# A change to a kernel

A Trainium2 kernel in raw Bass. Each change is traced through the code before it is run; then its result is given, and at the end why.

## The inputs

The reference program's inputs, by name, type and shape:

~~~text
x: float32 [4, 128, 1024]
ctx_2048: float32 [4, 2048, 1024]
mask_BxSxS2_ff0: float32 [4, 128, 2048]
L0_xattn_Wq: float32 [1024, 1024]
L0_xattn_bq: float32 [1024]
L0_xattn_Wk: float32 [1024, 1024]
L0_xattn_bk: float32 [1024]
L0_xattn_Wv: float32 [1024, 1024]
L0_xattn_bv: float32 [1024]
L0_attn_Wq: float32 [1024, 1024]
L0_attn_Wk: float32 [1024, 1024]
L0_attn_Wv: float32 [1024, 1024]
L0_attn_Wo: float32 [1024, 1024]
L0_attn_rms_w: float32 [1024]
L0_ffn_w_gate: float32 [4096, 1024]
L0_ffn_w_up: float32 [4096, 1024]
L0_ffn_w_down: float32 [1024, 4096]
L0_ffn_ln_weight: float32 [4096]
~~~

## The kernel

This version passes the check below. Parts that the changes do not touch are left out, as marked.

~~~python
import math
from contextlib import ExitStack
import numpy as np
import concourse.bass as bass
from concourse import mybir
ALU = mybir.AluOpType
ACT = mybir.ActivationFunctionType
F32 = mybir.dt.float32
F32R = mybir.dt.float32r
BF16 = mybir.dt.bfloat16
I16 = mybir.dt.int16
AX = mybir.AxisListType
P = 128
NB = 4
T = NB * P
E = 1024
EB = E // P
KL = 2048
KO = KL - P
KC = 4
KN = KO // KC
VT = KO // P
I = 4096
IC = I // 512
IB = I // P
NH = 16
HD = E // NH
R = 4
VR = 5
NA = 24
NK = NB * KC * 4
NC = 32
# ... lines 33 to 38 stand in the diff
    with es:
        base = (nc.sbuf_base + 31) // 32 * 32
        def at(name, kib, shape, dt):
            return nc.alloc_sbuf_tensor_at(name, shape, dt, offset=base + int(kib * KIB))
        x = at("x", 0, [P, NB, E], F32)
        raw = at("raw", 16, [P, R, 1024], F32)
        hi = at("hi", 32, [P, R, 1024], F32R)
        lo = at("lo", 48, [P, R, 1024], F32R)
        xh = at("xh", 64, [P, EB, T], F32R)
        xl = at("xl", 80, [P, EB, T], F32R)
        absw = at("absw", 96, [P, 2, 2048], F32)
        stage = at("stage", 116, [P, 2, E], F32)
# ... lines 51 to 53 left out
        vnew = at("vnew", 180, [P, NB, E], F32)
        sc = at("sc", 64, [P, 2, KL], F32)
        msk = at("msk", 80, [P, KL], F32)
        pT = at("pT", 88, [P, 16, P], F32)
        vring = at("vring", 96, [P, VR, E], F32)
# ... lines 59 to 65 stand in the diff
        rot1 = at("rot1", 200, [P, T], F32)
        tern = at("tern", 32, [P, 2, 2, EB, 512], BF16)
# ... lines 68 to 72 left out
        hid = at("hid", 108, [P, 2, 512], F32)
# ... lines 74 to 93 left out
        stats = small("stats", [P, NB, 2, 6])
        mv = small("mv", [P, NB, 2])
        rstd = small("rstd", [P, NB])
# ... lines 97 to 102 left out
        absacc = small("absacc", [P, 48])
# ... lines 104 to 112 left out
        hss = small("hss", [P, NB, IC])
# ... lines 114 to 116 left out
        junk = at("junk", at_small[0] / KIB, [P, 512], BF16)
        assert base + at_small[0] + 1024 <= nc.sbuf_usable_end, (base + at_small[0] + 1024, nc.sbuf_usable_end)
# ... lines 119 to 133 stand in the diff
        hi_done = sem("hi_done")
        lo_done = sem("lo_done")
        unit_used = sem("unit_used")
        abs_done = sem("abs_done")
        ln_var = sem("ln_var")
        ln_rstd = sem("ln_rstd")
# ... lines 140 to 142 left out
        trh_done = sem("trh_done")
        trl_done = sem("trl_done")
# ... lines 145 to 156 left out
        v_used = sem("v_used")
        pv_done = sem("pv_done")
        x_added = sem("x_added")
# ... lines 160 to 164 left out
        a_evac = sem("a_evac")
        o_done = sem("o_done")
# ... lines 167 to 180 left out
        hsq_done = sem("hsq_done")
        hid_done = sem("hid_done")
# ... lines 183 to 186 left out
        hqT_act = sem("hqT_act")
        hqT_dve = sem("hqT_dve")
# ... lines 189 to 260 stand in the diff
                    o = 32 * (h ^ 1)
                    sp.dma_start(qsw[32 * h:32 * h + 32, s, :], qraw[o:o + 32, s, :]).then_inc(swap_landed[s], 16)
            with sp.Fori(0, 4) as i:
# ... lines 264 to 274 stand in the diff
            for n in range(R):
                sp.wait_ge(lo_done, GC + NC - R + 1 + n)
                sp.dma_start(raw[:, n, :], wf[n]).then_inc(raw_landed[n], 16)
            with sp.Fori(0, NF // R - 1) as i:
                for k in range(R):
                    sp.wait_ge(w16_done, i * R + (k + 1))
                    sp.dma_start(raw[:, k, :], wf[i * R + (R + k)]).then_inc(raw_landed[k], 16)
            for b in range(NB):
                sp.wait_ge(fin, 2 * b + 2)
                sp.dma_start(out[b], x[:, b, :]).then_inc(out_landed, 16)
            sp.wait_ge(out_landed, 16 * NB)
        @block.gpsimd
        def _(pool):
            count = [0]
            powers = [0]
            def link(ins):
                count[0] += 1
                ins.then_inc(pchain, 1)
                pool.wait_ge(pchain, count[0])
            nc.gpsimd.memset(ones[:], 1.0).then_inc(prep, 1)
            link(nc.gpsimd.memset(mhalf[:], -0.5))
            def inv_sqrt(v, scale, eps, o):
                if powers[0]:
                    pool.wait_ge(ln_rstd, powers[0])
# ... lines 299 to 350 stand in the diff
                    act.wait_ge(back_done, j - 1)
                if bias is None:
                    nc.scalar.copy(blk[:, j % 2, :], bank(g % 2)).then_inc(blk_out, 1)
# ... lines 354 to 365 stand in the diff
                                     accum_out=rsum[:, b:b + 1]).then_inc(exp_done, 1)
            def take_probs(b):
                for m in (0, 2):
                    act.wait_ge(pt_done, 4 * b + m + 1)
                    if b > 0:
                        act.wait_ge(pv_done, b)
                    nc.scalar.copy(pT[:, 4 * m:4 * m + 4, :].rearrange("p c t -> p (c t)"),
# ... lines 373 to 403 stand in the diff
                    if 2 * b + h > 0:
# ... lines 405 to 450 stand in the diff
            gate_chunk(IC // 2 - 1, 0, False)
            gate_chunk(IC // 2 - 1, 1, True)
            for b in range(NB):
                for m in (0, 2):
                    act.wait_ge(hqT_mm, 4 * b + m + 1)
                    nc.scalar.copy(hqT[:, 8 * m:8 * m + 8, b * P:(b + 1) * P],
# ... lines 457 to 463 stand in the diff
            def link(ins):
                count[0] += 1
                ins.then_inc(chain, 1)
                dve.wait_ge(chain, count[0])
# ... lines 468 to 503 stand in the diff
                    if b > 0:
                        take_half_lo(2 * (n - 1))
# ... lines 506 to 515 stand in the diff
                    g = i * R + k
                    dve.wait_ge(projh_done, g + 1)
                    nc.vector.scalar_tensor_tensor(qkl[:, g, :], bank(k % 2), bxs[:, bass.ds(g, 1)], qkh[:, g, :],
                                                   ALU.add, ALU.subtract).then_inc(proj_free, 1)
                    split_lo(g + R, k)
            def take_back(j, dst, add):
                dve.wait_ge(back_done, j + 1)
                src = bank(4 + j % 2).rearrange("p (b f) -> p b f", b=NB)
                if add is None:
                    nc.vector.tensor_copy(dst, src).then_inc(back_free, 1)
# ... lines 526 to 532 stand in the diff
            take_back(7, vnew[:, :, 7 * P:8 * P], None)
            def take_scores(b, c):
                if c < 0:
                    dve.wait_ge(s_done, b + 1)
                else:
                    dve.wait_ge(unit_used, R + NA + 16 * b + 4 * (c + 1))
# ... lines 539 to 542 left out
                src = bank(4, P) if c < 0 else bank(c, KN)
# ... lines 544 to 549 left out
            def take_probs(b):
                for m in (1, 3):
                    dve.wait_ge(pt_done, 4 * b + m + 1)
                    if b > 0:
                        dve.wait_ge(pv_done, b)
                    nc.vector.tensor_copy(pT[:, 4 * m:4 * m + 4, :].rearrange("p c t -> p (c t)"),
                                          bank(4 + m % 2)).then_inc(pt_dve, 1)
                dve.wait_ge(exp_done, b + 1)
                nc.vector.reciprocal(rinv[:, b:b + 1], rsum[:, b:b + 1]).then_inc(rinv_done, 1)
                dve.wait_ge(rinv_done, b + 1)
            def add_attention(b):
                dve.wait_ge(pv_done, b + 1)
                for h in range(2):
# ... lines 563 to 573 stand in the diff
                        take_scores(b, n // 4)
                row_max(b)
# ... lines 576 to 588 stand in the diff
                    j = i * R + k
                    split_lo(j + (GC + R), k)
# ... lines 591 to 594 left out
                    nc.vector.tensor_tensor(rot1[:].rearrange(rows, b=NB), qraw[:, k % 2, :].rearrange(rows, b=NB),
                                            cosT[:].unsqueeze(1).broadcast_to(table), ALU.mult).then_inc(rot_mul, 1)
                    dve.wait_ge(swap_landed[k % 2], i * 128 + 64 * (k // 2 + 1))
                    sw = qsw[:, k % 2, :].rearrange(rows, b=NB)
                    nc.vector.tensor_tensor(sw, sw, sinT[:].unsqueeze(1).broadcast_to(table),
                                            ALU.mult).then_inc(rot_mul, 1)
                    dve.wait_ge(rot_mul, i * 8 + (2 * k + 2))
                    nc.vector.tensor_tensor(qkT[:, j, :], rot1[:], qsw[:, k % 2, :], ALU.add).then_inc(rot_done, 1)
            for j in range(16, 24):
                split_lo(GC + R + j, j % R)
                if j > 16:
                    take_back(8 + j - 17, vtok[:, :, (j - 17) * P:(j - 16) * P], None)
            take_back(15, vtok[:, :, 7 * P:8 * P], None)
# ... lines 608 to 618 stand in the diff
                    cols = slice(512 * h, 512 * h + 512)
                    ins = nc.vector.scalar_tensor_tensor(stage[:, n % 2, cols], bank(6 + h), rstd[:, b:b + 1],
# ... lines 621 to 632 stand in the diff
                if j > 24:
                    xs = x[:, :, (j - 25) * P:(j - 24) * P]
# ... lines 635 to 637 left out
            dve.wait_ge(abs_done, 48)
            acc = absacc[:, 0:32].rearrange("p (c m u) -> p m c u", m=2, u=2)
            link(nc.vector.tensor_reduce(tot[:, 0:1], acc[:, 0], AX.XY, ALU.add))
            link(nc.vector.tensor_reduce(tot[:, 1:2], acc[:, 1], AX.XY, ALU.add))
            nc.vector.tensor_reduce(tot[:, 2:3], absacc[:, 32:48], AX.X, ALU.add).then_inc(mean_mm, 1)
            dve.wait_ge(mean_mm, 2)
# ... lines 644 to 652 stand in the diff
            link(nc.vector.tensor_scalar(amax[:], amax[:], 1e-5, None, ALU.max))
            link(nc.vector.reciprocal(s127[:], amax[:]))
            link(nc.vector.tensor_scalar(s127[:], s127[:], 127.0, None, ALU.mult))
            for b in range(NB):
                link(nc.vector.tensor_scalar(xq16[:, b, :], xn3[:, b, :], s127[:, b:b + 1], 127.0,
                                             ALU.mult, ALU.min))
# ... lines 659 to 676 left out
            def hidden_chunk(i, c2, last):
                dve.wait_ge(hid_done, i * 8 + (4 * c2 + 4))
                for b in range(NB):
# ... lines 680 to 691 left out
                    cols = bass.ds(i * 1024 + 512 * c2, 512)
# ... lines 693 to 697 left out
            with dve.Fori(0, IC // 2 - 1) as i:
                for c2 in range(2):
                    hidden_chunk(i, c2, False)
            hidden_chunk(IC // 2 - 1, 0, False)
            hidden_chunk(IC // 2 - 1, 1, True)
            dve.wait_ge(hsq_done, 2 + 4 * IC)
# ... lines 704 to 710 stand in the diff
            link(nc.vector.scalar_tensor_tensor(hsc[:], s127[:], 127.0, rstd[:], ALU.mult, ALU.mult))
            link(nc.vector.tensor_scalar(yscale[:], amax[:], 1.0 / 127.0, wmean[:, 2:3], ALU.mult, ALU.mult))
            dve.wait_ge(gu_done, 4 * IC)
            for b in range(NB):
                if b >= 2:
                    dve.wait_ge(hqT_mm, 4 * (b - 1))
                link(nc.vector.tensor_scalar(hq16[:], hw[:, b, :], hsc[:, b:b + 1], 127.0, ALU.mult, ALU.min))
# ... lines 718 to 726 left out
            for b in range(NB):
                for h in range(2):
                    dve.wait_ge(y_done, 2 * b + h + 1)
                    xs = x[:, b, 512 * h:512 * h + 512]
                    nc.vector.scalar_tensor_tensor(xs, bank(2 * b + h), yscale[:, b:b + 1], xs,
                                                   ALU.mult, ALU.add).then_inc(fin, 1)
        @block.tensor
        def _(pe):
            pe.sem_inc(unit_used, R)
            def three(o, wh, wl_, mh, ml, first, last):
# ... lines 737 to 743 stand in the diff
                    if m >= 2:
# ... lines 745 to 751 stand in the diff
                pe.wait_ge(lo_done, g + 1)
                pe.wait_ge(free, count)
                for c in range(EB):
                    w = slice(c * P, (c + 1) * P)
                    ins = three(bank(k % 2), hi[:, k, w], lo[:, k, w], xh[:, c, :], xl[:, c, :], c == 0, c == EB - 1)
                ins.then_inc(unit_used, 1)
                return ins
# ... lines 759 to 802 left out
            def values(b):
                pe.wait_ge(exp_done, b + 1)
                pe.wait_ge(s_evac, min(5 * (b + 1) + 1, 5 * NB))
                for m in range(4):
                    if m >= 2:
                        pe.wait_ge(pt_act if m % 2 == 0 else pt_dve, 2 * b + 1)
                    for c in range(4):
                        t = 4 * m + c
                        ins = nc.tensor.transpose(ps[:, 4 + m % 2, c * P:(c + 1) * P],
                                                  sc[:, b % 2, t * P:(t + 1) * P], ident[:])
                    ins.then_inc(pt_done, 1)
                pe.wait_ge(pt_act, 2 * b + 2)
                pe.wait_ge(pt_dve, 2 * b + 2)
# ... lines 816 to 827 stand in the diff
            pe.wait_ge(back_free, 8)
# ... lines 829 to 852 left out
            def attend_scores(b):
                t = slice(b * P, (b + 1) * P)
                for q in range(4):
                    if b > 0:
                        pe.wait_ge(a_evac, 4 * (b - 1) + q + 1)
                    for j in range(4):
                        h = head(q, j)
                        r = slice(HD * (h % 2), HD * (h % 2) + HD)
                        ins = nc.tensor.matmul(ps[:, 2 + q, j * P:(j + 1) * P], qkT[r, EB + h // 2, t],
                                               qkT[r, h // 2, t], start=True, stop=True)
                    ins.then_inc(a_done, 1)
            def attend_values(b):
                pe.wait_ge(a_evac, 4 * b + 4)
                if b > 0:
                    pe.wait_ge(staged, 2 * NB + b)
                for q in range(4):
# ... lines 869 to 884 stand in the diff
                if j > 24:
# ... lines 886 to 889 left out
            nc.tensor.matmul(ps[:, 7, 0:3], ones[:], tot[:, 0:3], start=True, stop=True).then_inc(mean_mm, 1)
            for b in range(NB):
                pe.wait_ge(xq_done, b + 1)
                for c in range(EB):
                    ins = nc.tensor.transpose(bank(b).bitcast(BF16)[:, c * P:(c + 1) * P],
# ... lines 895 to 948 left out
    return rot_cos, rot_sin, decay.reshape(P, 4, 512), np.eye(P, dtype=np.float32)
# ... lines 950 to 953 left out
    ctx = a["ctx_2048"]
# ... lines 955 to 957 left out
    kt = ctx[:, :KO, :].reshape(NB, KC, KN, 4, 2, P).transpose(0, 1, 3, 5, 4, 2).reshape(NK, P, 2 * KN)
# ... lines 959 to 984 left out
~~~

## The check

Each version is built for the chip and then run in the instruction-level simulator with its race detector on. The run must end, and the outputs must be finite and agree with the reference within bounds. A version can fail by a data race, a semaphore race, a deadlock, NaN or inf, wrong values, a read of memory that it has not written, or a refusal by the build. The simulator fills memory that was never written with NaN and refuses most reads of bytes that still belong to an earlier tile.

## Change 1, to the kernel above

~~~diff
--- before.py
+++ after.py
@@ -33,6 +33,20 @@
 GC = NA + NK
 NF = 96
 NGU = 64
+def ring_plan():
+    order = [("k", n) for n in range(16 + R)]
+    for b in range(1, NB):
+        order += [("k", 16 * b + n) for n in range(R, 16 + R) if 16 * b + n < NK]
+        order += [("v", VT * (b - 1) + t) for t in range(VT)]
+    order += [("v", VT * (NB - 1) + t) for t in range(VT)]
+    slots = R + VR
+    place = {unit: (n % slots, n // slots) for n, unit in enumerate(order)}
+    return order, place
+ORDER, PLACE = ring_plan()
+RA = NA // R
+RC = RA + len(ORDER) // (R + VR) + 1
+assert len(ORDER) % (R + VR) >= R
+RF = RC + NC // R
 KIB = 1024
 def build(nc, x_in, mask, wx, bx, kt, ctx, wl, wf, lnw, rmsw, rot_cos, rot_sin, decay, ident_in, out):
     es = ExitStack()
@@ -59,7 +73,7 @@
         qkT = at("qkT", 124, [P, 2 * EB, T], F32)
         vtok = at("vtok", 156, [P, NB, E], F32)
         dmask = at("dmask", 172, [P, 4, 512], F32)
-        asb = at("asb", 180, [P, 4, 512], F32)
+        asb = at("asb", 180, [P, 2, 4, 512], F32)
         qraw = at("qraw", 188, [P, 2, T], F32)
         qsw = at("qsw", 192, [P, 2, T], F32)
         wrms = at("wrms", 112, [P, E], F32)
@@ -119,15 +133,17 @@
         ps = es.enter_context(nc.psum_tensor("ps", [P, 8, 512], F32))
         def bank(n, cols=512):
             return ps[:, n, 0:cols]
+        def ring(s):
+            return raw[:, s, :] if s < R else vring[:, s - R, :]
         def sem(name):
             return es.enter_context(nc.semaphore(name))
-        x_landed = sem("x_landed")
+        x_landed = [sem(f"x_landed{b}") for b in range(NB)]
         const_landed = sem("const_landed")
         lconst_landed = sem("lconst_landed")
         lnb_landed = sem("lnb_landed")
         raw_landed = [sem(f"raw_landed{s}") for s in range(R)]
         abs_landed = [sem(f"abs_landed{s}") for s in range(2)]
-        v_landed = [sem(f"v_landed{s}") for s in range(VR)]
+        vring_landed = [sem(f"vring_landed{s}") for s in range(VR)]
         mask_landed = sem("mask_landed")
         swap_landed = [sem(f"swap_landed{s}") for s in range(2)]
         out_landed = sem("out_landed")
@@ -189,72 +205,65 @@
         down_used = sem("down_used")
         y_done = sem("y_done")
         fin = sem("fin")
+        def landed(eng, unit):
+            s, n = PLACE[unit]
+            eng.wait_ge(raw_landed[s] if s < R else vring_landed[s - R], 16 * ((RA if s < R else 0) + n + 1))
+            return ring(s)
         block = es.enter_context(nc.Block())
         @block.sync
         def _(sp):
             for b in range(NB):
-                sp.dma_start(x[:, b, :], x_in[b]).then_inc(x_landed, 16)
+                sp.dma_start(x[:, b, :], x_in[b]).then_inc(x_landed[b], 16)
             sp.dma_start(ident[:], ident_in).then_inc(const_landed, 16)
             sp.dma_start(bxs[:], bx).then_inc(const_landed, 16)
             def load_unit(g, s, src, cols=1024):
                 if not (isinstance(g, int) and g < R):
                     sp.wait_ge(lo_done, g - (R - 1))
                 sp.dma_start(raw[:, s, 0:cols], src).then_inc(raw_landed[s], 16)
-            def load_abs(n, s):
-                if not (isinstance(n, int) and n < 2):
-                    sp.wait_ge(abs_done, n - 1)
-                sp.dma_start(absw[:, s, :].rearrange("p (u c) -> p u c", u=2),
-                             wf[bass.ds(2 * n, 2)].rearrange("u p c -> p u c")).then_inc(abs_landed[s], 16)
             for g in range(R):
                 load_unit(g, g, wx[g])
-            for n in range(2):
-                load_abs(n, n)
             with sp.Fori(0, NA // R - 1) as i:
                 for k in range(R):
                     load_unit(i * R + (R + k), k, wx[i * R + (R + k)])
-                    load_abs(i * R + (2 + k), k % 2)
             def load_mask(b):
                 if b == 0:
                     sp.wait_ge(unit_used, R + NA)
                 else:
                     sp.wait_ge(s_evac, 5 * b)
                 sp.dma_start(msk[:], mask[b]).then_inc(mask_landed, 16)
-            def load_keys(b, units):
-                for n in units:
-                    g = NA + 16 * b + n
-                    load_unit(g, n % R, kt[16 * b + n], 2 * KN)
-                    if b == 0 and n < 2:
-                        load_abs(NA - 2 + n, n)
-            def load_values(b):
-                for t in range(VT):
-                    if t == 3 and b + 2 < NB:
-                        load_mask(b + 2)
-                    n = VT * b + t
-                    if n == 0:
-                        sp.wait_ge(abs_done, NA)
-                    if n >= VR:
-                        sp.wait_ge(v_used, n - VR + 1)
-                    sp.dma_start(vring[:, t % VR, :], ctx[b, t * P:(t + 1) * P, :]).then_inc(v_landed[t % VR], 16)
-            load_keys(0, range(R))
-            load_mask(0)
-            load_keys(0, range(R, 16))
-            load_keys(1, range(R))
-            load_mask(1)
-            for b in range(1, NB):
-                load_keys(b, range(R, 16))
-                if b + 1 < NB:
-                    load_keys(b + 1, range(R))
-                load_values(b - 1)
+            for n, unit in enumerate(ORDER):
+                kind, u = unit
+                slot, _ = PLACE[unit]
+                if n < R:
+                    sp.wait_ge(lo_done, NA - R + n + 1)
+                elif n < R + VR:
+                    sp.wait_ge(abs_done, NA)
+                else:
+                    before, v = ORDER[n - R - VR]
+                    if before == "k":
+                        sp.wait_ge(lo_done, NA + v + 1)
+                    else:
+                        sp.wait_ge(v_used, v + 1)
+                if kind == "k":
+                    dst, src = ring(slot)[:, 0:2 * KN], kt[u]
+                else:
+                    dst, src = ring(slot), ctx[u // VT, (u % VT) * P:(u % VT + 1) * P, :]
+                sp.dma_start(dst, src).then_inc(raw_landed[slot] if slot < R else vring_landed[slot - R], 16)
+                if unit in (("k", 3), ("k", 19), ("v", 2), ("v", VT + 2)):
+                    load_mask({("k", 3): 0, ("k", 19): 1, ("v", 2): 2, ("v", VT + 2): 3}[unit])
+            last = {PLACE[unit][0]: unit for unit in ORDER}
             for j in range(R):
-                load_unit(GC + j, j, wl[j])
-            load_values(NB - 1)
+                kind, v = last[j]
+                sp.wait_ge(*((lo_done, NA + v + 1) if kind == "k" else (v_used, v + 1)))
+                sp.dma_start(raw[:, j, :], wl[j]).then_inc(raw_landed[j], 16)
             sp.wait_ge(pv_done, NB)
             sp.dma_start(dmask[:], decay).then_inc(lconst_landed, 16)
             sp.dma_start(cosT[:], rot_cos).then_inc(lconst_landed, 16)
             sp.dma_start(sinT[:], rot_sin).then_inc(lconst_landed, 16)
             sp.dma_start(wrms[:], rmsw.partition_broadcast(P)).then_inc(lconst_landed, 16)
             for n in range(2):
-                load_abs(NA + n, n)
+                sp.dma_start(absw[:, n, :].rearrange("p (u c) -> p u c", u=2),
+                             wf[2 * (NA + n):2 * (NA + n) + 2].rearrange("u p c -> p u c")).then_inc(abs_landed[n], 16)
             def swap_halves(j, s):
                 sp.wait_ge(rot_raw, j + 3)
                 for h in range(4):
@@ -264,11 +273,8 @@
                 for k in range(R):
                     load_unit(i * R + (GC + R + k), k, wl[i * R + (R + k)])
                     swap_halves(i * R + k, k % 2)
-                    load_abs(i * R + (NA + 2 + k), k % 2)
             for j in range(16, 28):
                 load_unit(GC + R + j, j % R, wl[R + j])
-                if j < 22:
-                    load_abs(NA + 2 + j, j % 2)
             sp.wait_ge(a_evac, 16)
             sp.wait_ge(o_done, NB)
             sp.dma_start(lnb[:], lnw.partition_broadcast(P)).then_inc(lnb_landed, 16)
@@ -299,52 +305,60 @@
                 powers[0] += 1
                 link(nc.gpsimd.tensor_scalar(vpe[:, 0:v.shape[1]], v, scale, eps, ALU.mult, ALU.add))
                 nc.gpsimd.tensor_tensor(o, vpe[:, 0:v.shape[1]], mhalf[:, 0:v.shape[1]], ALU.pow).then_inc(ln_rstd, 1)
-            for which in range(2):
-                pool.wait_ge(ln_var, which + 1)
-                inv_sqrt(mv[:, :, 1], 1.0, 1e-5, rstd[:])
+            for n in range(2 * NB):
+                pool.wait_ge(ln_var, n + 1)
+                inv_sqrt(mv[:, n % NB, 1:2], 1.0, 1e-5, rstd[:, n % NB:n % NB + 1])
             for b in range(NB):
                 pool.wait_ge(sq_done, 2 * b + 2)
                 link(nc.gpsimd.tensor_tensor(ssq[:, b, 0:1], ssq[:, b, 0:1], ssq[:, b, 1:2], ALU.add))
                 inv_sqrt(ssq[:, b, 0:1], 1.0 / E, 1e-5, rstd[:, b:b + 1])
-            pool.wait_ge(ln_var, 3)
-            inv_sqrt(mv[:, :, 1], 1.0, 1e-5, rstd[:])
+            for b in range(NB):
+                pool.wait_ge(ln_var, 2 * NB + b + 1)
+                inv_sqrt(mv[:, b, 1:2], 1.0, 1e-5, rstd[:, b:b + 1])
             pool.wait_ge(hstat, 1)
             inv_sqrt(hsum[:], 1.0 / I, 1e-6, rstd[:])
         @block.scalar
         def _(act):
-            def split_hi(g, s, cols=1024):
-                rounds = g // R if isinstance(g, int) else None
-                act.wait_ge(raw_landed[s], 16 * (rounds + 1))
-                act.wait_ge(unit_used, g + 1)
-                nc.scalar.copy(hi[:, s, 0:cols], raw[:, s, 0:cols]).then_inc(hi_done, 1)
-            def split_hi_loop(i, first, k):
-                act.wait_ge(raw_landed[k], i * 16 + 16 * (first // R + 1))
+            def split_hi(i, first, k, rounds):
+                act.wait_ge(raw_landed[k], i * 16 + 16 * (rounds + 1))
                 act.wait_ge(unit_used, i * R + (first + k + 1))
                 nc.scalar.copy(hi[:, k, :], raw[:, k, :]).then_inc(hi_done, 1)
-            def sum_abs(n, s, landed, dst):
-                act.wait_ge(abs_landed[s], landed)
+            def split_hi_keys(u):
+                src = landed(act, ("k", u))
+                act.wait_ge(unit_used, NA + u + 1)
+                nc.scalar.copy(hi[:, u % R, 0:2 * KN], src[:, 0:2 * KN]).then_inc(hi_done, 1)
+            def load_abs(n, s):
+                act.wait_ge(abs_done, n - 1)
+                act.dma_start(absw[:, s, :].rearrange("p (u c) -> p u c", u=2),
+                              wf[bass.ds(2 * n, 2)].rearrange("u p c -> p u c")).then_inc(abs_landed[s], 16)
+            def sum_abs(n, s, count, dst):
+                act.wait_ge(abs_landed[s], count)
                 nc.scalar.activation(absw[:, s, :], absw[:, s, :], ACT.Abs, accum_out=dst).then_inc(abs_done, 1)
-            def take_half(m, src=None):
+            def take_half(m, first_bank=2):
                 act.wait_ge(tr_done, m + 1)
                 n, h = m // 2, m % 2
                 b = n % NB
                 nc.scalar.copy(xh[:, 4 * h:4 * h + 4, b * P:(b + 1) * P],
-                               bank(2 + m % 2).rearrange("p (c t) -> p c t", c=4)).then_inc(trh_done, 1)
+                               bank(first_bank + m % 2).rearrange("p (c t) -> p c t", c=4)).then_inc(trh_done, 1)
             act.sem_inc(rot_raw, 2)
             act.sem_inc(hsq_done, 2)
-            for g in range(R):
-                split_hi(g, g)
+            for k in range(R):
+                split_hi(0, 0, k, 0)
+            for n in range(2):
+                act.dma_start(absw[:, n, :].rearrange("p (u c) -> p u c", u=2),
+                              wf[2 * n:2 * n + 2].rearrange("u p c -> p u c")).then_inc(abs_landed[n], 16)
             for m in range(8):
                 take_half(m)
             act.wait_ge(const_landed, 32)
             with act.Fori(0, 4) as i:
                 for k in range(R):
                     g = i * R + k
+                    sum_abs(g, k % 2, (i * 2 + (k // 2 + 1)) * 16, absacc[:, bass.ds(g, 1)])
                     act.wait_ge(unit_used, g + (R + 1))
                     nc.scalar.activation(qkh[:, g, :], bank(k % 2), ACT.Identity,
                                          bias=bxs[:, bass.ds(g, 1)]).then_inc(projh_done, 1)
-                    split_hi_loop(i, R, k)
-                    sum_abs(g, k % 2, (i * 2 + (k // 2 + 1)) * 16, absacc[:, bass.ds(g, 1)])
+                    split_hi(i, R, k, 1)
+                    load_abs(g + 2, k % 2)
             def block_out(j, g, used, bias):
                 act.wait_ge(unit_used, used)
                 if j >= 2:
@@ -354,12 +368,14 @@
                 else:
                     nc.scalar.activation(blk[:, j % 2, :], bank(g % 2), ACT.Identity, bias=bias).then_inc(blk_out, 1)
             for g in range(16, NA):
+                sum_abs(g, g % 2, 16 * (g // 2 + 1), absacc[:, g:g + 1])
                 block_out(g - 16, g, R + g + 1, bxs[:, g:g + 1])
                 if g + R < NA:
-                    split_hi(g + R, g % R)
+                    split_hi(0, g + R - g % R, g % R, (g + R) // R)
                 else:
-                    split_hi(g + R, g % R, 2 * KN)
-                sum_abs(g, g % 2, 16 * (g // 2 + 1), absacc[:, g:g + 1])
+                    split_hi_keys(g + R - NA)
+                if g + 2 < NA:
+                    load_abs(g + 2, g % 2)
             def exp_row(b):
                 act.wait_ge(max_done, b + 1)
                 nc.scalar.activation(sc[:, b % 2, :], sc[:, b % 2, :], ACT.Exp, bias=negmax[:, b:b + 1],
@@ -373,31 +389,33 @@
                                    bank(4 + m % 2)).then_inc(pt_act, 1)
             for b in range(NB):
                 for n in range(16):
-                    g = NA + 16 * b + n + R
-                    if g < GC:
-                        split_hi(g, g % R, 2 * KN)
+                    if 16 * b + n + R < NK:
+                        split_hi_keys(16 * b + n + R)
                     if b > 0 and n == 1:
                         exp_row(b - 1)
                 if b > 0:
                     take_probs(b - 1)
             exp_row(NB - 1)
+            take_probs(NB - 1)
             for j in range(R):
-                split_hi(GC + j, j)
-            take_probs(NB - 1)
+                split_hi(0, GC, j, RC)
             for m in range(8, 16):
                 take_half(m)
             with act.Fori(0, 4) as i:
                 for k in range(R):
                     j = i * R + k
+                    sum_abs(j, k % 2, (i * 2 + (k // 2 + 1 + NA // 2)) * 16, absacc[:, bass.ds(j + NA, 1)])
                     act.wait_ge(unit_used, j + (GC + R + 1))
                     act.wait_ge(rot_done, j + 1)
                     nc.scalar.copy(qraw[:, k % 2, :], bank(k % 2)).then_inc(rot_raw, 1)
-                    split_hi_loop(i, GC + R, k)
-                    sum_abs(j, k % 2, (i * 2 + (k // 2 + 1 + NA // 2)) * 16, absacc[:, bass.ds(j + NA, 1)])
+                    split_hi(i, GC + R, k, RC + 1)
+                    load_abs(j + (NA + 2), k % 2)
             for j in range(16, 24):
+                sum_abs(NA + j, j % 2, 16 * ((NA + j) // 2 + 1), absacc[:, NA + j:NA + j + 1])
                 block_out(8 + j - 16, NA + j, R + GC + j + 1, None)
-                split_hi(GC + R + j, j % R)
-                sum_abs(NA + j, j % 2, 16 * ((NA + j) // 2 + 1), absacc[:, NA + j:NA + j + 1])
+                split_hi(0, GC + R + j - j % R, j % R, RC + 1 + j // R)
+                if j < 22:
+                    load_abs(NA + 2 + j, j % 2)
             for b in range(NB):
                 for h in range(2):
                     act.wait_ge(o_done, b + 1)
@@ -405,46 +423,50 @@
                         act.wait_ge(sq_done, 2 * b + h)
                     nc.scalar.activation(junk[:], bank(6 + h), ACT.Square,
                                          accum_out=ssq[:, b, h:h + 1]).then_inc(sq_done, 1)
-                take_half(16 + 2 * b)
-                take_half(17 + 2 * b)
+                take_half(16 + 2 * b, 0)
+                take_half(17 + 2 * b, 0)
             for j in range(24, NC):
                 block_out(16 + j - 24, NA + j, R + GC + j + 1, None)
                 if j + R < NC:
-                    split_hi(GC + R + j, j % R)
+                    split_hi(0, GC + R + j - j % R, j % R, RC + 1 + j // R)
             def to_int(n, s, landed, col, waited):
                 act.wait_ge(raw_landed[s], landed)
                 if waited is not None:
                     act.wait_ge(tern_done, waited)
                 nc.scalar.activation(w16[:, s, :], raw[:, s, :], ACT.Copy,
                                      scale=wscale[:, col:col + 1]).then_inc(w16_done, 1)
-            R0 = (GC + NC) // R
             act.wait_ge(scales, 1)
             for n in range(8):
-                to_int(n, n % R, 16 * (R0 + n // R + 1), n // 4, n - 3 if n >= 4 else None)
+                to_int(n, n % R, 16 * (RF + n // R + 1), n // 4, n - 3 if n >= 4 else None)
             for b in range(NB):
                 act.wait_ge(xqT_mm, b + 1)
                 if b % 2 == 0:
                     nc.scalar.copy(xqT[:, :, b * P:(b + 1) * P],
                                    bank(b).bitcast(BF16).rearrange("p (c t) -> p c t", c=EB)).then_inc(xqT_done, 1)
             act.wait_ge(scales, 2)
+            def square(i, c2, b):
+                q = i * 8 + (4 * c2 + b)
+                act.wait_ge(hid_done, q + 5)
+                act.wait_ge(hsq_done, q + 2)
+                nc.scalar.activation(junk[:], hid[:, b % 2, :], ACT.Square,
+                                     accum_out=hss[:, b, bass.ds(i * 2 + c2, 1)]).then_inc(hsq_done, 1)
             def gate_chunk(i, c2, last):
                 for b in range(NB):
                     q = i * 8 + (4 * c2 + b)
+                    if not last:
+                        for k in range(2):
+                            u = 2 * b + k
+                            n = i * 16 + (8 * (c2 + 1) + u)
+                            to_int(n, u % R, i * 64 + 16 * (RF + (8 * (c2 + 1) + u) // R + 1), u // 4, n - 3)
+                    else:
+                        to_int(NGU + b, b, 16 * (RF + NGU // R + 1), 2, NGU + b - 3)
                     act.wait_ge(gu_done, q + 1)
                     act.wait_ge(hid_done, q + 3)
                     nc.scalar.activation(silu[:, b % 2, :], bank(2 * b), ACT.Silu,
                                          scale=scg[:, b:b + 1]).then_inc(silu_done, 1)
-                    if not last:
-                        for k in range(2):
-                            u = 2 * b + k
-                            n = i * 16 + (8 * (c2 + 1) + u)
-                            to_int(n, u % R, i * 64 + 16 * (R0 + (8 * (c2 + 1) + u) // R + 1), u // 4, n - 3)
-                    else:
-                        to_int(NGU + b, b, 16 * (R0 + NGU // R + 1), 2, NGU + b - 3)
-                    act.wait_ge(hid_done, q + 5)
-                    act.wait_ge(hsq_done, q + 2)
-                    nc.scalar.activation(junk[:], hid[:, b % 2, :], ACT.Square,
-                                         accum_out=hss[:, b, bass.ds(i * 2 + c2, 1)]).then_inc(hsq_done, 1)
+                    if b > 0:
+                        square(i, c2, b - 1)
+                square(i, c2, NB - 1)
             with act.Fori(0, IC // 2 - 1) as i:
                 for c2 in range(2):
                     gate_chunk(i, c2, False)
@@ -457,7 +479,7 @@
                                    bank(4 * (b % 2) + m).bitcast(BF16).rearrange("p (c t) -> p c t", c=8))\
                         .then_inc(hqT_act, 1)
             for n in range(NGU + 4, NF):
-                to_int(n, n % R, 16 * (R0 + n // R + 1), 2, n - 3)
+                to_int(n, n % R, 16 * (RF + n // R + 1), 2, n - 3)
         @block.vector
         def _(dve):
             count = [0]
@@ -468,36 +490,35 @@
             dve.sem_inc(proj_free, 2)
             dve.sem_inc(rot_done, 2)
             dve.sem_inc(hid_done, 4)
+            def split_lo_keys(u):
+                dve.wait_ge(hi_done, NA + u + 1)
+                nc.vector.tensor_tensor(lo[:, u % R, 0:2 * KN], ring(PLACE["k", u][0])[:, 0:2 * KN],
+                                        hi[:, u % R, 0:2 * KN], ALU.subtract).then_inc(lo_done, 1)
             def split_lo(g, s, cols=1024):
                 dve.wait_ge(hi_done, g + 1)
                 nc.vector.tensor_tensor(lo[:, s, 0:cols], raw[:, s, 0:cols], hi[:, s, 0:cols],
                                         ALU.subtract).then_inc(lo_done, 1)
-            def layer_stats(which):
-                for b in range(NB):
-                    if which == 0:
-                        dve.wait_ge(x_landed, 16 * NB)
-                    for h in range(2):
-                        ins = nc.vector.bn_stats(stats[:, b, h, :], x[:, b, 512 * h:512 * h + 512])
+            def layer_stats(b):
+                for h in range(2):
+                    ins = nc.vector.bn_stats(stats[:, b, h, :], x[:, b, 512 * h:512 * h + 512])
                 link(ins)
-                for b in range(NB):
-                    ins = nc.vector.bn_aggr(mv[:, b, :], stats[:, b, :, :].rearrange("p h s -> p (h s)"))
-                ins.then_inc(ln_var, 1)
+                nc.vector.bn_aggr(mv[:, b, :], stats[:, b, :, :].rearrange("p h s -> p (h s)")).then_inc(ln_var, 1)
             def normalise(dst, b):
                 return nc.vector.tensor_scalar(dst, x[:, b, :], mv[:, b, 0:1], rstd[:, b:b + 1],
                                                ALU.subtract, ALU.mult)
-            def take_half_lo(m):
+            def take_half_lo(m, first_bank=2):
                 dve.wait_ge(trh_done, m + 1)
                 n, h = m // 2, m % 2
                 b = n % NB
                 dst = slice(4 * h, 4 * h + 4)
                 nc.vector.tensor_tensor(xl[:, dst, b * P:(b + 1) * P],
-                                        bank(2 + m % 2).rearrange("p (c t) -> p c t", c=4),
+                                        bank(first_bank + m % 2).rearrange("p (c t) -> p c t", c=4),
                                         xh[:, dst, b * P:(b + 1) * P], ALU.subtract).then_inc(trl_done, 1)
             def norm_stage(first, rstd_at):
-                dve.wait_ge(ln_rstd, rstd_at)
                 for b in range(NB + 1):
                     n = first + b
                     if b < NB:
+                        dve.wait_ge(ln_rstd, rstd_at + b + 1)
                         if n >= 2:
                             dve.wait_ge(tr_done, 2 * n - 2)
                         normalise(stage[:, n % 2, :], b).then_inc(staged, 1)
@@ -506,10 +527,12 @@
                         take_half_lo(2 * (n - 1) + 1)
             dve.wait_ge(const_landed, 32)
             nc.vector.tensor_copy(identb[:], ident[:]).then_inc(prep, 1)
-            layer_stats(0)
+            for b in range(NB):
+                dve.wait_ge(x_landed[b], 16)
+                layer_stats(b)
+            norm_stage(0, 0)
             for g in range(R):
                 split_lo(g, g)
-            norm_stage(0, 1)
             dve.wait_ge(const_landed, 32)
             with dve.Fori(0, 4) as i:
                 for k in range(R):
@@ -526,7 +549,10 @@
                 else:
                     nc.vector.tensor_tensor(dst, src, add, ALU.add).then_inc(back_free, 1)
             for g in range(16, NA):
-                split_lo(g + R, g % R, 1024 if g + R < NA else 2 * KN)
+                if g + R < NA:
+                    split_lo(g + R, g % R)
+                else:
+                    split_lo_keys(g + R - NA)
                 j = g - 16
                 if j > 0:
                     take_back(j - 1, vnew[:, :, (j - 1) * P:j * P], None)
@@ -563,11 +589,12 @@
                     xs = x[:, b, 512 * h:512 * h + 512]
                     nc.vector.scalar_tensor_tensor(xs, bank(6 + h), rinv[:, b:b + 1], xs,
                                                    ALU.mult, ALU.add).then_inc(x_added, 1)
+                dve.wait_ge(x_added, 2 * b + 2)
+                layer_stats(b)
             for b in range(NB):
                 for n in range(16):
-                    g = NA + 16 * b + n + R
-                    if g < GC:
-                        split_lo(g, g % R, 2 * KN)
+                    if 16 * b + n + R < NK:
+                        split_lo_keys(16 * b + n + R)
                     if n == 0:
                         take_scores(b, -1)
                     if n % 4 == 3:
@@ -576,13 +603,11 @@
                 if b > 0:
                     take_probs(b - 1)
                     add_attention(b - 1)
+            take_probs(NB - 1)
+            add_attention(NB - 1)
+            norm_stage(NB, NB)
             for j in range(R):
                 split_lo(GC + j, j)
-            take_probs(NB - 1)
-            add_attention(NB - 1)
-            dve.wait_ge(x_added, 2 * NB)
-            layer_stats(1)
-            norm_stage(NB, 2)
             dve.wait_ge(lconst_landed, 64)
             with dve.Fori(0, 4) as i:
                 for k in range(R):
@@ -608,11 +633,11 @@
             def take_decayed(b):
                 for q in range(4):
                     dve.wait_ge(a_done, 4 * b + q + 1)
-                    if b > 0:
-                        dve.wait_ge(o_done, b)
-                    nc.vector.tensor_tensor(asb[:, q, :], bank(2 + q), dmask[:, q, :], ALU.mult).then_inc(a_evac, 1)
+                    if b > 1:
+                        dve.wait_ge(o_done, b - 1)
+                    nc.vector.tensor_tensor(asb[:, b % 2, q, :], bank(2 + q), dmask[:, q, :], ALU.mult).then_inc(a_evac, 1)
             def norm_output(b):
-                dve.wait_ge(ln_rstd, 3 + b)
+                dve.wait_ge(ln_rstd, 2 * NB + b + 1)
                 n = 2 * NB + b
                 dve.wait_ge(tr_done, 2 * n - 2)
                 for h in range(2):
@@ -621,12 +646,13 @@
                                                          wrms[:, cols], ALU.mult, ALU.mult)
                 ins.then_inc(staged, 1)
             take_decayed(0)
+            take_decayed(1)
             for b in range(NB):
                 norm_output(b)
-                take_half_lo(16 + 2 * b)
-                take_half_lo(17 + 2 * b)
-                if b + 1 < NB:
-                    take_decayed(b + 1)
+                if b + 2 < NB:
+                    take_decayed(b + 2)
+                take_half_lo(16 + 2 * b, 0)
+                take_half_lo(17 + 2 * b, 0)
             for j in range(24, NC):
                 if j + R < NC:
                     split_lo(GC + R + j, j % R)
@@ -644,9 +670,10 @@
             link(nc.vector.tensor_scalar(wmean[:, 0:3], ps[:, 7, 0:3], 1.0 / (I * E), 1e-5, ALU.mult, ALU.max))
             nc.vector.reciprocal(wscale[:, 0:3], wmean[:, 0:3]).then_inc(scales, 1)
             dve.wait_ge(back_free, 24)
-            layer_stats(2)
-            dve.wait_ge(ln_rstd, 3 + NB)
-            for b in range(NB):
+            for b in range(NB):
+                layer_stats(b)
+            for b in range(NB):
+                dve.wait_ge(ln_rstd, 3 * NB + b + 1)
                 link(normalise(xn3[:, b, :], b))
                 link(nc.vector.tensor_reduce(amax[:, b:b + 1], xn3[:, b, :], AX.X, ALU.max,
                                              apply_absolute_value=True))
@@ -704,7 +731,7 @@
             nc.vector.tensor_reduce(hsum[:], hss[:], AX.X, ALU.add).then_inc(hstat, 1)
             dve.wait_ge(hstat, 1)
             link(nc.vector.tensor_reduce(amax[:], hmax[:], AX.X, ALU.max))
-            dve.wait_ge(ln_rstd, 4 + NB)
+            dve.wait_ge(ln_rstd, 4 * NB + 1)
             link(nc.vector.tensor_tensor(amax[:], amax[:], rstd[:], ALU.mult))
             link(nc.vector.tensor_scalar(amax[:], amax[:], 1e-5, None, ALU.max))
             link(nc.vector.reciprocal(s127[:], amax[:]))
@@ -737,7 +764,7 @@
                 nc.tensor.matmul(o, wh, mh, start=first, stop=False)
                 nc.tensor.matmul(o, wh, ml, start=False, stop=False)
                 return nc.tensor.matmul(o, wl_, mh, start=False, stop=last)
-            def transpose_tile(n):
+            def transpose_tile(n, first_bank=2):
                 pe.wait_ge(staged, n + 1)
                 for h in range(2):
                     m = 2 * n + h
@@ -745,7 +772,7 @@
                         pe.wait_ge(trl_done, m - 1)
                     for c in range(4):
                         f = (4 * h + c) * P
-                        ins = nc.tensor.transpose(ps[:, 2 + m % 2, c * P:(c + 1) * P], stage[:, n % 2, f:f + P],
+                        ins = nc.tensor.transpose(ps[:, first_bank + m % 2, c * P:(c + 1) * P], stage[:, n % 2, f:f + P],
                                                   ident[:])
                     ins.then_inc(tr_done, 1)
             def project(g, k, free, count):
@@ -816,12 +843,9 @@
                 if b > 0:
                     pe.wait_ge(x_added, 2 * b)
                 for t in range(16):
-                    if t < VT:
-                        pe.wait_ge(v_landed[t % VR], 16 * (3 * b + t // VR + 1))
+                    rhs = landed(pe, ("v", VT * b + t)) if t < VT else vnew[:, b, :]
                     for h in range(2):
-                        cols = slice(512 * h, 512 * h + 512)
-                        rhs = vring[:, t % VR, cols] if t < VT else vnew[:, b, cols]
-                        ins = nc.tensor.matmul(bank(6 + h), pT[:, t, :], rhs, start=(t == 0), stop=(t == 15))
+                        ins = nc.tensor.matmul(bank(6 + h), pT[:, t, :], rhs[:, 512 * h:512 * h + 512], start=(t == 0), stop=(t == 15))
                     if t < VT:
                         ins.then_inc(v_used, 1)
                 ins.then_inc(pv_done, 1)
@@ -869,16 +893,16 @@
                     for j in range(4):
                         h = head(q, j)
                         ins = nc.tensor.matmul(ps[:, 6 + h // 8, (h % 8) * HD:(h % 8 + 1) * HD],
-                                               asb[:, q, j * P:(j + 1) * P], vtok[:, b, h * HD:(h + 1) * HD],
+                                               asb[:, b % 2, q, j * P:(j + 1) * P], vtok[:, b, h * HD:(h + 1) * HD],
                                                start=True, stop=True)
                 ins.then_inc(o_done, 1)
             attend_scores(0)
+            attend_scores(1)
             for b in range(NB):
                 attend_values(b)
-                transpose_tile(2 * NB + b)
-                if b + 1 < NB:
-                    pe.wait_ge(trl_done, 4 * NB + 2 * b + 2)
-                    attend_scores(b + 1)
+                if b + 2 < NB:
+                    attend_scores(b + 2)
+                transpose_tile(2 * NB + b, 0)
             pe.wait_ge(trl_done, 24)
             for j in range(24, NC):
                 project(GC + j, j % R, blk_out, j - 9)
~~~

### Trace

1. The diff, in order.
- Constants: `ring_plan` gives `ORDER` and `PLACE` over 9 slots (4 `raw`, 5 `vring`); `RA`, `RC`, `RF` are new.
- `asb` grows to `[P, 2, 4, 512]` at 180 KiB.
- `x_landed` becomes four semaphores, and `v_landed` becomes `vring_landed`.
- SP: keys and values share the ring; most absw loads move to the ACT queue.
- Pool: one rstd column per power, with new `ln_var` counts.
- ACT: new split helpers, `sum_abs` first, `load_abs` last, `take_probs` before the wl splits, squares delayed by one block, `RF` in place of `R0`.
- DVE: per-block statistics, `norm_stage` before `split_lo`, double-buffered `asb`, new `ln_rstd` thresholds.
- PE: values read the ring; attention scores run two ahead; output transposes move to banks 0 and 1.

2. Ring numbers. `ORDER` is k0..19, k20..35, v0..14, k36..51, v15..29, k52..63, v30..44, v45..59: 64 + 60 = 124. 124 // 9 = 13, remainder 7, so slots 0..3 each hold 14 units and the assert 7 >= 4 holds. RA = 6, RC = 6 + 13 + 1 = 20, RF = 28. A unit in raw slot s waits for `16 * (6 + n + 1)`: six wx loads came first. The first wl load is number 21, and `split_hi(0, GC, j, RC)` waits for 16 * 21. The loop uses RC + 1 with `i * 16`; j = 23 gives RC + 1 + 5, hence load 27; the last, j = 27, gives load 28. The first wf unit is load 29, and `RF + 0 + 1` is 29. All agree.

3. Is any ring slot overwritten early? Units 0..3 wait for `lo_done` 21..24, the lo reads of wx 20..23. Units 4..8 wait for `abs_done` 24, since vring 96..116 KiB overlaps absw 96..112. Load 9 (k9, slot 0) waits for `lo_done` NA + 1, so k0 has been read by both hi and lo, because DVE waits for `hi_done`. Load 45 (v9) waits for v0's `v_used`; load 51 (k36) waits for v6. The wl loads wait for v53..v56, orders 117..120 in slots 0..3. No slot has two loads in flight, so the Trainium skill's DMA page warning about two DMAs sharing one semaphore does not bite.

4. Can SP's single queue block itself? Mask 0 follows k3 and waits for `unit_used` 28, needing only wx, k0 and earlier work. Mask 1 follows k19 and waits for `s_evac` 5; DVE issues `split_lo_keys(19)` before `take_scores(0, 3)`, and k19 is loaded. Mask 2 follows v2 and waits for 10; DVE needs k35 at most, already loaded. Mask 3 follows v17 and waits for 15; k51 is at order 66 and v17 at 69. Load v9 needs v0 used, and PE's values(0) needs take_probs(0), which ACT runs after key 35. The queue advances. In `values`, PE waits through `landed` for each v before its matmul. The key widths are 2 * 480 = 960, written and read alike.

5. absw on the ACT queue. ACT issues n = 0, 1 first. At g, `sum_abs` waits for `16 * (g // 2 + 1)`, then `load_abs(g + 2)` waits for `abs_done` g + 1, supplied by that same sum. For g = 15 it loads 17; for 16..21 it loads 18..23, and none after. Each slot has 12 loads. SP loads 24 and 25 after `pv_done` 4, so the vring readers are finished; the wait at j = 0 is 13 * 16. The loop loads 26..41, the tail 42..47, ending at wf row 95. `abs_done` reaches 48. Before those SP loads ACT needs nothing that SP has not already issued.

6. Statistics. In the first round DVE waits for `x_landed[b]` 16 before reading. `link` covers the last `bn_stats` before `bn_aggr`; VectorE is strict FIFO, so the first is finished too. The `ln_rstd` count is 4, then 8, then 12 after the RMS powers, 16 after the third statistics, 17 last. DVE waits b + 1, NB + b + 1, 2NB + b + 1, 3NB + b + 1 and 17. Does Pool overwrite rstd[:, 0] in round two while normalise still reads it? The trigger is a later DVE `bn_aggr` behind a chain wait, so no. mv[:, 0] is rewritten only after DVE waited for round one's rstd. `vpe` is guarded by Pool's own `ln_rstd` wait.

7. `norm_stage` before `split_lo`: would PE need `lo_done` before transposing? Projection reads all of xh, so the transposes must precede it; the PE call sites are left out. ACT's four splits need only the initial `unit_used` 4. In round two ACT's wl splits need `unit_used` up to GC + 4, met by key unit 63, and wl loads depend only on values. ACT then reaches `take_half(8)`, and DVE is already staging. No cycle.

8. `asb` takes 2 * 8 = 16 KiB, 180..196, so its second half lies on qraw 188..192 and qsw 192..196. Are those still live? `take_decayed(1)` waits for `a_done`, whose matmuls read rotated qkT. DVE itself performed the last reads of qraw and qsw, and had waited on `swap_landed`, so the DMA reads of qraw are over. vnew's PE reads ended by pv_done. The positions in lines 68 to 72 are left out; nothing printed is live at 188..196 during attention.

9. Two-ahead attention. DVE: decayed 0, decayed 1, norm 0, decayed 2, lo halves 16 and 17. PE: scores 0, scores 1, values 0, scores 2, transpose tile 8. Scores 1 waits for `a_evac` 1..4; scores 2 for 5..8; decayed 2 waits for `o_done` 1 before overwriting asb[0]; decayed 3 for `o_done` 2. Values 1 waits for `a_evac` 8 and `staged` 9, so ACT's squares and DVE's norm have finished with banks 6 and 7. ACT then needs tr_done 17 and 18, supplied after scores 2. At b = 3 no scores remain and the chain drains.

10. Do transposes into banks 0 and 1 meet old readers? Block 23's reads of those banks are consumed through `blk_out` and precede ACT's squares, which lead through Pool and `staged` to tile 8. Tile 9 waits for `trl_done` 17 and 18, so each bank is free. Both `take_half` and `take_half_lo` pass 0. `project(GC + 24)` follows `trl_done` 24. Scores keep banks 2..5.

11. Gate reorder. ACT runs silu(q), then square(q - 1). DVE's hid(q), double-buffered, needs square q - 2, issued before silu(q). The chunk's last square is issued after its loop. `to_int` waits for tern n - 4, two blocks back, whose silu is already issued; at b = 0 it belongs to the previous chunk. In the last chunk unit 67 needs tern 63, likewise earlier. DVE's order in lines 680 to 691 is left out, but either placement of tern around hid closes.

12. No fault was found. The riskiest new access is `asb[:, 1]` over qraw and qsw, closed by `dve.wait_ge(a_done, 4 * b + q + 1)` and DVE's earlier `swap_landed` waits. The next is ring reuse, closed by the waits on `lo_done` and `v_used`. The forecast is that this version passes; the remaining risk lies in left-out allocations and PE lines.

Verdict before the run: it passes the check (chance of passing: 84 in 100).

### Result

The version passed the check.

## Why change 1 passed

A near version deadlocked:

~~~text
DeadlockException: Deadlock detected!
simulate(): machine quiescent with 25 timeline(s) still parked — deadlock:
  core 0 I-1126: parked on SemWait { wait: SyncWait { sync_type: semaphore, id: 104, ant_name: Some("raw_landed0"), wait_mode: sem_ge_imm, wait_value: Some(336), wait_reg: None }, receive_overhead_ns: 4 }
  core 0 I-2284: parked on SemWait { wait: SyncWait { sync_type: semaphore, id: 119, ant_name: Some("hi_done"), wait_mode: sem_ge_imm, wait_value: Some(89), wait_reg: None }, receive_overhead_ns: 7 }
[cut]
~~~

From that version to this one (the hunks that bear on the fault; 12 others are left out):

~~~diff
--- before.py
+++ after.py
@@ -396,7 +397,7 @@
                     take_probs(b - 1)
             exp_row(NB - 1)
+            take_probs(NB - 1)
             for j in range(R):
                 split_hi(0, GC, j, RC)
-            take_probs(NB - 1)
             for m in range(8, 16):
                 take_half(m)
@@ -599,11 +604,9 @@
                     take_probs(b - 1)
                     add_attention(b - 1)
+            take_probs(NB - 1)
+            add_attention(NB - 1)
+            norm_stage(NB, NB)
             for j in range(R):
                 split_lo(GC + j, j)
-            take_probs(NB - 1)
-            add_attention(NB - 1)
-            dve.wait_ge(x_added, 2 * NB)
-            layer_stats(1)
-            norm_stage(NB, 2)
             dve.wait_ge(lconst_landed, 64)
             with dve.Fori(0, 4) as i:
~~~

The easiest place to break is the hand-over from the last values to the first wl loads. `last` maps slots 0 to 3 to v53 to v56, and SP waits on `v_used` before `sp.dma_start(raw[:, j, :], wl[j])`. Those four units belong to block 3. PE's `values(3)` multiplies them by pT, which ACT and DVE fill in `take_probs(NB - 1)`. This version issues that call on both engines before `split_hi(0, GC, j, RC)` and `split_lo(GC + j, j)`, so nothing it needs lies behind it.

The near version issued the splits first. Its message shows a wait for `raw_landed0` at 336 = 16 * (20 + 1), the first wl load of slot 0, which fits ACT's split. It also shows `hi_done` at 89 = 24 + 64 + 1, which fits DVE's `split_lo(GC, 0)`. The engine names are likely, since the message gives only instruction ids. The cycle is: split, wl load, `v_used`, `values(3)`, `take_probs(3)`, which sits behind the split on the same in-order stream.

The rule comes from the code: a wait may not depend on work issued later on its own engine.

The trace in hindsight. The forecast was right. Steps 3, 4 and 7 together carry it: v53 to v56 gate the wl loads, values need `take_probs`, and "wl loads depend only on values". The trace noted the moved `take_probs` only in step 1 and never said that the old order would close a cycle; step 12 ranked `asb` first instead. Steps 7, 8 and 11 leaned in part on left-out lines: the PE call sites, the allocations near `asb`, and DVE's order in the hidden chunk. The result settles those doubts for the simulator only; the chip was not run.

To carry over. When loads of a later phase reuse ring slots freed by a consumer, check on each engine that the work feeding that consumer is issued before any wait on those loads, above all at the last block.
